# A change to a kernel

A Trainium2 kernel in raw Bass. Each change is traced through the code before it is run; then its result is given, and at the end why.

## The inputs

From the reference program:

~~~python
kernel_name = 'mk_hybrid_d1_jaxref_r4_621779'
_drawn_inputs = setup_inputs
def setup_inputs(seed: int=0):
    np.random.seed(seed)
    _w = jnp.asarray
    def _L0_attn_a_setup():
        import jax, jax.numpy as jnp
        import numpy as np
        NUM_HEADS = 16
        HIDDEN = 256
        HEAD_DIM = HIDDEN // NUM_HEADS
        GROUP_SIZE = 64
        def _attention(q, k, v, head_dim):
            scores = jnp.einsum('bghqd,bghkd->bghqk', q, k) / head_dim ** 0.5
            w = jax.nn.softmax(scores, axis=-1)
            return jnp.einsum('bghqk,bghkd->bghqd', w, v)
        key = jax.random.key(seed)
        k1, k2, k3 = jax.random.split(key, 3)
        hidden_states = jax.random.normal(k1, (2, 2048, HIDDEN), dtype=jnp.float32)
        w_qkv = jax.random.normal(k2, (3 * HIDDEN, HIDDEN), dtype=jnp.float32) * 0.02
        b_qkv = jax.random.normal(k3, (3 * HIDDEN,), dtype=jnp.float32) * 0.02
        return {'hidden_states': hidden_states, 'w_qkv': w_qkv, 'b_qkv': b_qkv}
    _L0_attn_a_in = _L0_attn_a_setup()
    def _L0_attn_b_setup():
        import jax, jax.numpy as jnp
        import numpy as np
        HIDDEN = 256
        HEADS = 16
        BATCH = 2
        SEQ = 512
        key = jax.random.key(seed)
        k1, k2, k3 = jax.random.split(key, 3)
        x = jax.random.normal(k1, (BATCH, SEQ, HIDDEN), dtype=jnp.float32)
        w_qkv = jax.random.normal(k2, (3 * HIDDEN, HIDDEN), dtype=jnp.float32)
        w_o = jax.random.normal(k3, (HIDDEN, HIDDEN), dtype=jnp.float32)
        return {'x': x, 'w_qkv': w_qkv, 'w_o': w_o}
    _L0_attn_b_in = _L0_attn_b_setup()
    def _L0_ffn_setup():
        import jax, jax.numpy as jnp
        import numpy as np
        key = jax.random.key(seed)
        k1, k2, k3, k4 = jax.random.split(key, 4)
        B, T, M = (4, 512, 256)
        E, F = (16, 1024)
        x = jax.random.normal(k1, (B, T, M), dtype=jnp.float32) * 0.02
        Wg = jax.random.normal(k2, (M, E), dtype=jnp.float32) * 0.02
        w1 = jax.random.normal(k3, (E, M, F), dtype=jnp.float32) * 0.02
        w2 = jax.random.normal(k4, (E, F, M), dtype=jnp.float32) * 0.02
        return {'x': x, 'Wg': Wg, 'w1': w1, 'w2': w2}
    _L0_ffn_in = _L0_ffn_setup()
    _d = {'L0_attn_a_hidden_states': _L0_attn_a_in['hidden_states'], 'L0_attn_a_w_qkv': _L0_attn_a_in['w_qkv'], 'L0_attn_a_b_qkv': _L0_attn_a_in['b_qkv'], 'L0_attn_b_w_qkv': _L0_attn_b_in['w_qkv'], 'L0_attn_b_w_o': _L0_attn_b_in['w_o'], 'L0_ffn_Wg': _L0_ffn_in['Wg'], 'L0_ffn_w1': _L0_ffn_in['w1'], 'L0_ffn_w2': _L0_ffn_in['w2']}
    _x0 = _d['L0_attn_a_hidden_states']
    _d['L0_attn_a_hidden_states'] = jax.random.normal(jax.random.fold_in(jax.random.key(seed), 1), (16, 1024, 256), dtype=_x0.dtype)
    del _x0
    return _d
def setup_inputs(seed=0):
    import zlib
    import numpy as np
    out = dict(_drawn_inputs(seed))
    spreads = {}
    factors = {}
    for name, (base, spread) in spreads.items():
        noise = np.random.default_rng([zlib.crc32(name.encode()), seed]).standard_normal(out[name].shape)
        drawn = base * np.exp(spread * noise) if base else spread * noise
        out[name] = jnp.asarray(drawn.astype(out[name].dtype))
    for name, factor in factors.items():
        out[name] = (out[name] * factor).astype(out[name].dtype)
    return out
~~~

## The kernel

This version passes the check below. Parts that the changes do not touch are left out, as marked.

~~~python
from contextlib import ExitStack
import concourse.bass as bass
from concourse import mybir
ALU = mybir.AluOpType
ACT = mybir.ActivationFunctionType
AX_X = mybir.AxisListType.X
F32 = mybir.dt.float32
F32R = mybir.dt.float32r
BF16 = mybir.dt.bfloat16
U32 = mybir.dt.uint32
EPS = 1e-5
def tools(nc, ctx, stage):
    own = []
    def sb(name, shape, dt):
        return ctx.enter_context(nc.sbuf_tensor(f"{stage}_{name}", shape, dt))
    def ps(name, shape):
        return ctx.enter_context(nc.psum_tensor(f"{stage}_{name}", shape, F32))
    def sem(name):
        own.append(nc.alloc_semaphore(f"{stage}_{name}"))
        return own[-1]
# ... lines 21 to 30 left out
def after(eng, sem, value):
    if isinstance(value, int) and value <= 0:
        return
    eng.wait_ge(sem, value)
# ... lines 35 to 45 left out
    def __init__(self, eng, sem, per, before=0):
        self.eng, self.sem, self.per, self.before, self.n = eng, sem, per, before, 0
# ... lines 48 to 62 left out
class Shared:
# ... lines 64 to 77 left out
    def settle(self, eng):
        eng.sem_inc(self.settled, 1)
def window_attention_stage(nc, T, x, wT, bias, att):
    N, D = x.shape
    G = 512
    NG = N // G
    H, HD, W = 16, 16, 32
# ... lines 85 to 87 left out
    with ExitStack() as ctx:
        sb, ps, sem = tools(nc, ctx, "a")
# ... lines 90 to 102 left out
        O = [sb(f"o{s}", [128, H, HD], F32) for s in range(2)]
# ... lines 104 to 109 left out
        rden = sb("rden", [128, H], F32)
# ... lines 111 to 119 left out
        psO = ps("psO", [128, 4, 128])
# ... lines 121 to 126 left out
        s_done, s_shifted, p_ready, pc_ready = sem("s_done"), sem("s_shifted"), sem("p_ready"), sem("pc_ready")
        pt_ready = sem("pt_ready")
        pv_done, oT_ready, turned = sem("pv_done"), sem("oT_ready"), sem("turned")
        o_ready, o_used, dve_seq, pool_seq = sem("o_ready"), sem("o_used"), sem("dve_seq"), sem("pool_seq")
        first_keys_ready = sem("first_keys_ready")
        var_ready = sem("var_ready")
        mx_ready, rden_ready = sem("mx_ready"), sem("rden_ready")
# ... lines 134 to 139 left out
        def _(sp):
# ... lines 141 to 143 left out
            sp.dma_start(b_v[:], bias[2 * D:3 * D].rearrange("(o d) -> o d", o=1).broadcast_to([128, D])).then_inc(w_loaded, 16)
# ... lines 145 to 161 left out
        def _(pool):
# ... lines 163 to 174 left out
            for s in range(2):
                nc.gpsimd.memset(VA[s][:, :, :, HD:HD + 1], 1.0).then_inc(set_up, 1)
            pool.wait_ge(w_loaded, 48)
            def inverse_deviation(g):
                pool.wait_ge(stats_ready, g + 1)
                T.settle(pool)
                after(pool, xn_ready, g)
                T.settle(pool)
                nc.gpsimd.tensor_scalar(var_eps[:], mv[:, :, 1], EPS, None, ALU.add).then_inc(var_ready, 1)
                pool.wait_ge(var_ready, g + 1)
                T.settle(pool)
                nc.gpsimd.tensor_tensor(rstd[:], var_eps[:], exponent[:], ALU.pow).then_inc(rstd_ready, 1)
            def spread_weights(n, b):
                pool.wait_ge(pc_ready, n + 1)
                T.settle(pool)
                after(pool, pv_done, n - 1)
                T.settle(pool)
                for w in range(4):
# ... lines 193 to 195 left out
                    T.settle(pool)
            def add_bias(g, s, i, t):
                pool.wait_ge(o_ready, 4 * g + t + 1)
                T.settle(pool)
                if t == 0:
                    after(pool, att_stored[s], 32 * i)
                    T.settle(pool)
                nc.gpsimd.tensor_tensor(AT[s][:, t, :].rearrange("p (a j d) -> p j a d", a=2, d=HD), O[t % 2][:].rearrange("p (j a) d -> p j a d", a=2),
                                        b_v[:].rearrange("p (j a d) -> p j a d", a=2, d=HD), ALU.add).then_inc(o_used, 1)
                pool.wait_ge(o_used, 4 * g + t + 1)
                T.settle(pool)
# ... lines 207 to 224 left out
        def _(act):
            act.wait_ge(set_up, 2)
            def split_hi(g):
                act.wait_ge(xT_done, g + 1)
                after(act, proj_done, 8 * g)
                nc.scalar.activation(xhi[:], psT[:], ACT.Copy).then_inc(hi_ready, 1)
            def take(g, s, part):
# ... lines 232 to 239 left out
                else:
                    if part == 4:
                        after(act, pv_done, 4 * (g - 1))
                    last = nc.scalar.activation(VA[s][:, part - 4, :, 0:HD], src[:, 0:D].rearrange("p (h d) -> p h d", h=H), ACT.Copy)
                last.then_inc(proj_taken, 1)
            def spread_keys(g, s, heads):
# ... lines 246 to 248 left out
                for h in range(*heads):
                    last = nc.scalar.activation(KBD[s][:, 0, :, h, :], KT[:, 0, :].rearrange("p (w k) -> p w k", w=NW), ACT.Copy,
# ... lines 251 to 253 left out
            def exps(n, b):
                act.wait_ge(s_shifted, n + 1)
                nc.scalar.activation(PR[b][:], PR[b][:], ACT.Exp, scale=HD ** -0.5).then_inc(p_ready, 1)
            def take_values(n, b):
                act.wait_ge(pv_done, n + 1)
                after(act, turned, n - 1)
                nc.scalar.activation(OT[b][:], psO[:], ACT.Copy).then_inc(oT_ready, 1)
# ... lines 261 to 301 left out
        def _(dve):
# ... lines 303 to 312 left out
            def variances(g):
                dve.wait_ge(dve_seq, g + 1)
                T.settle(dve)
                after(dve, rstd_ready, g)
                T.settle(dve)
# ... lines 318 to 320 left out
            def normal_tokens(g, s):
                dve.wait_ge(rstd_ready, g + 1)
                after(dve, xT_done, g - 1)
                for t in range(4):
                    last = nc.vector.tensor_scalar(XN[s][:, t, :], X[s][:, t, :], mv[:, t, 0:1], rstd[:, t:t + 1],
                                                   ALU.subtract, ALU.mult)
# ... lines 327 to 330 left out
            def spread_keys(g, s, heads):
# ... lines 332 to 334 left out
                for h in range(*heads):
                    last = nc.vector.tensor_scalar(KBD[s][:, 1, :, h, :], KT[:, 1, :].rearrange("p (w k) -> p w k", w=NW), head_mask[:, h:h + 1], None, ALU.mult)
                if heads[1] == 8:
                    last.then_inc(keys_ready, 1)
            def softmax(n, b):
# ... lines 340 to 343 left out
                nc.vector.tensor_tensor(PR[b][:], psS[b][:], mx[:].unsqueeze(2).broadcast_to([128, H, W]), ALU.subtract).then_inc(s_shifted, 1)
            def weights_by_key(n, b):
                dve.wait_ge(p_ready, n + 1)
                after(dve, pt_ready, 4 * (n - 1))
                nc.vector.transpose(PC[b][:], PR[b][:]).then_inc(pc_ready, 1)
            def divide(n, b):
                dve.wait_ge(turned, n + 1)
                nc.vector.reciprocal(rden[:].rearrange("p (c h) -> p c h", c=4), psX[:, :, :, HD]).then_inc(rden_ready, 1)
                dve.wait_ge(rden_ready, n + 1)
                after(dve, o_used, n - 1)
                nc.vector.tensor_tensor(O[b][:].rearrange("p (c h) d -> p c h d", c=4), psX[:, :, :, 0:HD],
                                        rden[:].rearrange("p (c h) -> p c h", c=4).unsqueeze(3).broadcast_to([128, 4, 4, HD]), ALU.mult).then_inc(o_ready, 1)
# ... lines 356 to 385 left out
        def _(pe):
# ... lines 387 to 418 left out
            def values(g, s, t):
                n = 4 * g + t
                if t == 0:
                    pe.wait_ge(proj_taken, 8 * g + 8)
                pe.wait_ge(pt_ready, 4 * n + 4)
                after(pe, oT_ready, n)
                for c in range(4):
                    for h in range(4):
                        last = nc.tensor.matmul(psO[32 * h:32 * h + 32, c, :], VA[s][:, t, 4 * c + h, :], PT[t % 2][:, 4 * c + h, :],
                                                start=True, stop=True)
                last.then_inc(pv_done, 1)
            def turn(n, b):
                pe.wait_ge(oT_ready, n + 1)
                after(pe, o_ready, n)
# ... lines 433 to 438 left out
            def group(g, s, i):
                for t in range(4):
# ... lines 441 to 452 left out
                    if t > 0:
                        values(g, s, t - 1)
                    elif not (isinstance(g, int) and g == 0):
                        values(g - 1, 1 - s, 3)
# ... lines 457 to 461 left out
            values(NG - 1, 1, 3)
# ... lines 463 to 471 left out
def routing_stage(nc, T, R, stage, x, Wg, att=None, x_out=None):
    N, D = x.shape
    E, C, CH = R.E, R.C, R.columns
    TI = 8
    G = 128 * TI
    NG = N // G
# ... lines 478 to 486 left out
    with ExitStack() as ctx:
        sb, ps, sem = tools(nc, ctx, stage)
# ... lines 489 to 535 left out
        psE = ps("psE", [128, G // 4])
# ... lines 537 to 575 left out
        def _(pool):
# ... lines 577 to 593 left out
            def inverse_deviation(q):
                pool.wait_ge(stats_ready, q + 1)
                after(pool, xn_ready, q - 1)
                nc.gpsimd.tensor_scalar(minus_mean[:], mv[:, :, 0], -1.0, None, ALU.mult)
# ... lines 598 to 601 left out
                nc.gpsimd.tensor_tensor(shift[q % 2][:], minus_mean[:], rstd[q % 2][:], ALU.mult).then_inc(shift_ready, 1)
            def entries(g):
# ... lines 604 to 606 left out
                for v in range(2):
                    nc.gpsimd.tensor_tensor(entry[s][:, :, v], onehot[s][:].unsqueeze(3).broadcast_to([128, TI, E, CE]),
                                            what[s][:, v].unsqueeze(2).broadcast_to([128, TI, E, CE]), ALU.mult).then_inc(entry_ready, 1)
# ... lines 610 to 615 left out
        def _(act):
            def normalise(q):
                act.wait_ge(shift_ready, q + 1)
                after(act, xT_done, q - 1)
                for t in range(TI):
                    last = nc.scalar.activation(XN[q % 2][:, t, :], XO[q % 3][:, t, :], ACT.Identity,
                                                bias=shift[q % 2][:, t:t + 1], scale=rstd[q % 2][:, t:t + 1])
                last.then_inc(xn_ready, 1)
            def take_transposed(q):
                act.wait_ge(xT_done, q + 1)
                after(act, by_expert_done, q - 1)
                nc.scalar.activation(xT[q % 2][:], psT[:], ACT.Copy).then_inc(xT_ready, 1)
            def take_by_expert(q):
                act.wait_ge(by_expert_done, q + 1)
                after(act, logits_done, q)
                nc.scalar.activation(logits_by_expert[:], psE[:], ACT.Copy).then_inc(by_expert_taken, 1)
            for g in range(-3, NG):
# ... lines 633 to 637 left out
                if here(g + 3):
                    normalise(g + 3)
# ... lines 640 to 642 left out
        def _(dve):
# ... lines 644 to 668 left out
            def choose(g, ahead):
                bc = lambda v: v[:].unsqueeze(2).broadcast_to([128, TI, E])
# ... lines 671 to 678 left out
                nc.vector.tensor_tensor(below[:].rearrange("p (j h) e -> p j h e", h=2), by_tile,
                                        halves(mx).unsqueeze(3).broadcast_to([128, TI // 2, 2, E]), ALU.subtract).then_inc(below_ready, 1)
                ahead(1)
                dve.wait_ge(below_ready, g + 1)
                seq.did(nc.vector.scalar_tensor_tensor(out=marks[:], in0=below[:], scalar=0.0,
                                                       in1=rank[:].unsqueeze(1).broadcast_to([128, TI, E]),
                                                       op0=ALU.is_equal, op1=ALU.mult))
# ... lines 686 to 705 left out
            def encode(g):
                s = g % 2
                wide = lambda v: v.unsqueeze(2).broadcast_to([128, TI, CE])
# ... lines 709 to 711 left out
                nc.vector.reciprocal(share[:], total[:]).then_inc(share_ready, 1)
                dve.wait_ge(places_done, g + 1)
                seq.did(nc.vector.tensor_tensor(picked[:], psC[:], onehot[s][:], ALU.mult))
# ... lines 715 to 721 left out
                nc.vector.tensor_tensor(in_column[:], columns[:].unsqueeze(1).broadcast_to([128, TI, CE]), wide(column[:]), ALU.is_equal)
# ... lines 723 to 725 left out
                nc.vector.tensor_tensor(what[s][:, 0], in_column[:], wide(tokens[:, TI * g:TI * g + TI]), ALU.mult)
                nc.vector.tensor_tensor(what[s][:, 1], in_column[:], wide(share[:]), ALU.mult).then_inc(codes_ready, 1)
                after(dve, table_done, g - 1)
                nc.vector.tensor_tensor(in_row[s][:], rows[:].unsqueeze(1).broadcast_to([128, TI, 128]),
                                        place_row[:].unsqueeze(2).broadcast_to([128, TI, 128]), ALU.is_equal).then_inc(in_row_ready, 1)
# ... lines 731 to 751 left out
        def _(pe):
# ... lines 753 to 761 left out
            def by_expert(q):
                pe.wait_ge(xT_ready, q + 1)
                after(pe, by_expert_taken, q)
                for k in range(2):
                    for j in range(4):
                        last = nc.tensor.matmul(psE[32 * j:32 * j + 32, :], wg[:, k, :], xT[q % 2][:, k, G // 4 * j:G // 4 * j + G // 4],
# ... lines 768 to 775 left out
            def places(g):
# ... lines 777 to 781 left out
                nc.tensor.matmul(psC[:, 4:8], ones[:], quads[:, 0:1].broadcast_to([128, 4, E]), start=False, **part)
                nc.tensor.matmul(psC[:].rearrange("p (a b c) e -> p a b c e", a=2, b=2)[:, :, 1], ones[:],
                                 pairs[:].rearrange("p (a b) e -> p a b e", a=2)[:, :, 0].unsqueeze(2).broadcast_to([128, 2, 2, E]), start=False, **part)
                nc.tensor.matmul(psC[:].rearrange("p (m c) e -> p m c e", c=2)[:, :, 1], ones[:],
                                 hot[:].rearrange("p (m c) e -> p m c e", c=2)[:, :, 0], start=False, **part)
                nc.tensor.matmul(psC[:], ones[:], counted[g % 2][:].unsqueeze(1).broadcast_to([128, TI, E]),
# ... lines 788 to 806 left out
def expert_stage(nc, T, R, stage, x, w1, w2):
    N = x.shape[0]
    E, D, F = w1.shape
    C = R.C
    G = 512 if C % 1024 == 0 else C // 2
    TI = G // 128
    NG = E * C // G
    NF = F // 128
    with ExitStack() as ctx:
        sb, ps, sem = tools(nc, ctx, stage)
# ... lines 817 to 837 left out
        psE = [ps(f"psE{s}", [128, 4, D]) for s in range(2)]
# ... lines 839 to 867 left out
        def _(pool):
            def gather(g, q, step=None):
# ... lines 870 to 872 left out
                T.settle(pool)
                after(pool, y_ready, g - 3)
                T.settle(pool)
                for t in range(TI):
                    if step is not None:
                        pool.wait_ge(h_hi_ready, step + t)
                        T.settle(pool)
                    nc.gpsimd.indirect_dma_start(XG[q][:, t, :], None, x, bass.IndirectOffsetOnAxis(ap=index[q][:, t:t + 1], axis=0),
                                                 bounds_check=N - 1, oob_is_err=False).then_inc(gathered[q], 16)
            def scatter(g, s, q):
                pool.wait_ge(y_ready, g + 1)
                T.settle(pool)
# ... lines 885 to 899 left out
        def _(act):
# ... lines 901 to 903 left out
            def split_x_hi(g, s):
                act.wait_ge(xT_done, g + 1)
                after(act, h_done, NF * (g - 1))
                nc.scalar.activation(xhi[s][:], psT[:, :, 0:G], ACT.Copy).then_inc(hi_ready, 1)
            def split_w_hi(s, e, c):
# ... lines 909 to 912 left out
                nc.scalar.activation(quarter(hi[s], part), quarter(raw, part), ACT.Copy).then_inc(hi_written, 1)
# ... lines 914 to 932 left out
        def _(dve):
# ... lines 934 to 941 left out
            def gather_statistics(g):
                dve.wait_ge(measured, g + 1)
                after(dve, std_ready, g)
                T.settle(dve)
# ... lines 946 to 948 left out
            def normalise(g, q):
                dve.wait_ge(std_ready, g + 1)
                nc.vector.reciprocal(rstd[:], std[:]).then_inc(rstd_ready, 1)
                dve.wait_ge(rstd_ready, g + 1)
                after(dve, xT_done, g)
                for t in range(TI):
                    last = nc.vector.tensor_scalar(XN[:, t, :], XG[q][:, t, :], mv[:, t, 0:1], rstd[:, t:t + 1], ALU.subtract, ALU.mult)
                last.then_inc(xn_ready, 1)
# ... lines 957 to 964 left out
            def add_outputs(g, s, e, q):
                dve.wait_ge(h_used, NF * g + NF)
                after(dve, scattered[s], 16 * TI * e)
                for t in range(TI):
                    last = nc.vector.scalar_tensor_tensor(out=Y[s][:, t, :], in0=psE[s][:, t, :], scalar=gate[q][:, t:t + 1],
                                                          in1=XG[q][:, t, :], op0=ALU.mult, op1=ALU.add)
# ... lines 971 to 977 left out
            normalise(0, 0)
# ... lines 979 to 983 left out
            def group(g, s, e, ws, q, turn):
                for f in range(NF):
# ... lines 986 to 998 left out
                    if f == 3 and next_is_there(g):
                        normalise(g + 1, (q + 1) % 4)
# ... lines 1001 to 1007 left out
        def _(pe):
# ... lines 1009 to 1024 left out
            def down(g, s, e, ws, f):
# ... lines 1026 to 1030 left out
                for t in range(TI):
                    tok = slice(128 * t, 128 * t + 128)
                    last = three_pass(nc, psE[s][:, t, :], [(h_hi[f % 2][:, tok], h_lo[f % 2][:, tok], w2_hi[ws][:, f, :], w2_lo[ws][:, f, :])],
# ... lines 1034 to 1047 left out
def projection_stage(nc, T, stage, x, wT, qk, v):
    N, D = x.shape
    G = 512
    NG = N // G
    H, HD = 16, 16
# ... lines 1053 to 1055 left out
    with ExitStack() as ctx:
        sb, ps, sem = tools(nc, ctx, stage)
# ... lines 1058 to 1063 left out
        VA = [sb(f"va{s}", [128, H, 4, HD + 1], F32) for s in range(2)]
# ... lines 1065 to 1108 left out
        def _(pool):
            for s in range(2):
                nc.gpsimd.memset(VA[s][:, :, :, HD:HD + 1], 1.0).then_inc(set_up, 1)
        @block.scalar
        def _(act):
# ... lines 1114 to 1117 left out
            def split_hi(g, s):
                act.wait_ge(xT_done, g + 1)
                after(act, v_done, 2 * g - 2)
                nc.scalar.activation(xhi[s][:], psT[:], ACT.Copy).then_inc(hi_ready, 1)
# ... lines 1122 to 1124 left out
            def group(g, s, i):
                after(act, qkv_stored[s], 80 * i)
                for c in range(4):
                    act.wait_ge(qk_done, 4 * g + c + 1)
                    nc.scalar.activation(QKH[s][:, c, :], psQ[c % 2][:], ACT.Copy, scale=D ** -0.5).then_inc(qk_hi_ready, 1)
                    if c == 2 and next_is_there(g):
                        split_hi(g + 1, 1 - s)
                for c in range(2):
                    act.wait_ge(v_done, 2 * g + c + 1)
                    nc.scalar.activation(VA[s][:, :, 2 * c:2 * c + 2, 0:HD].rearrange("p h t d -> p t h d"),
                                         psV[c][:].rearrange("p t (h d) -> p t h d", h=H), ACT.Copy, scale=D ** -0.5).then_inc(v_ready, 1)
# ... lines 1136 to 1139 left out
        def _(dve):
# ... lines 1141 to 1149 left out
            def gather_statistics(g):
                dve.wait_ge(measured, g + 1)
                after(dve, std_ready, g)
                T.settle(dve)
# ... lines 1154 to 1156 left out
            def normalise(g, s):
                dve.wait_ge(std_ready, g + 1)
                nc.vector.reciprocal(rstd[:], std[:]).then_inc(rstd_ready, 1)
                dve.wait_ge(rstd_ready, g + 1)
                after(dve, xT_done, g - 1)
                for t in range(4):
                    last = nc.vector.tensor_scalar(XN[s][:, t, :], X[s][:, t, :], mv[:, t, 0:1], rstd[:, t:t + 1],
                                                   ALU.subtract, ALU.mult)
                last.then_inc(xn_ready, 1)
# ... lines 1166 to 1168 left out
            for g in range(2):
# ... lines 1170 to 1173 left out
                if g == 0:
                    normalise(0, 0)
            def group(g, s, i):
                for c in range(4):
                    dve.wait_ge(qk_hi_ready, 4 * g + c + 1)
                    nc.vector.scalar_tensor_tensor(out=QKL[s][:, c, :], in0=psQ[c % 2][:], scalar=D ** -0.5,
                                                   in1=QKH[s][:, c, :].bitcast(F32), op0=ALU.mult, op1=ALU.subtract).then_inc(qk_lo_ready, 1)
                    if c == 0 and next_is_there(g):
                        normalise(g + 1, 1 - s)
# ... lines 1183 to 1214 left out
                                                                for k in range(2)])
                    last.then_inc(v_done, 1)
            groups(pe, NG, group)
def attention_stage(nc, T, stage, x, qk, v, woT, out):
    N, D = x.shape
    S = 1024
    B = N // S
    H, HD = 16, 16
    PB = H // 2
    NP = B * PB
    KC = S // 128
    QROW, MROW = 48, 50
    NG = 21
    OUT_SCALE = S / float(S - 1) ** 0.5 * S ** -0.5 * D ** -0.5
    xb = x.rearrange("(b p q c) d -> b c q p d", q=4, c=2, p=128)
    ob = out.rearrange("(b q c p) d -> b c q p d", q=4, c=2, p=128)
    qkp = qk.rearrange("r (u x) d n -> u x r d n", x=2)
    vp = v.rearrange("b p s (u x) k w -> u b p s (x k w)", x=2)
    with ExitStack() as ctx:
        sb, ps, sem = tools(nc, ctx, stage)
        Q = [sb(f"q{j}", [128, S], F32R) for j in range(4)]
        K = [sb(f"k{j}", [128, S], F32R) for j in range(4)]
        V = [sb(f"v{j}", [128, 2, 2, KC // 2, HD + 1], F32) for j in range(4)]
        P = sb("p", [128, 4 * KC, 512], F32)
        best = [sb(f"best{s}", [128, 2, 2, KC], F32) for s in range(2)]
        mx = [sb(f"mx{s}", [128, 2 * KC], F32) for s in range(2)]
        nm = [sb(f"nm{s}", [2 * KC, 128], F32) for s in range(2)]
        nm_hi = [sb(f"nm_hi{s}", [2 * KC, 128], F32R) for s in range(2)]
# ... lines 1243 to 1248 stand in the diff
        oT_lo = sb("oT_lo", [128, 2, S], F32R)
        X = [sb(f"x{r}", [128, D], F32) for r in range(4)]
        Y = [sb(f"y{r}", [128, D], F32) for r in range(4)]
        w_raw = sb("w_raw", [128, 2, D], F32)
        w_hi = sb("w_hi", [128, 2, D], F32R)
        w_lo = sb("w_lo", [128, 2, D], F32R)
        psM = [ps(f"psM{s}", [128, 2, 512]) for s in range(2)]
        psE = ps("psE", [128, 3, 512])
        psO = ps("psO", [128, 512])
        w_loaded, w_hi_ready, w_ready, ones_ready = sem("w_loaded"), sem("w_hi_ready"), sem("w_ready"), sem("ones_ready")
        qkv_loaded = [sem(f"qkv_loaded{j}") for j in range(4)]
        max_loaded = [sem(f"max_loaded{j}") for j in range(4)]
        x_loaded = [sem(f"x_loaded{r}") for r in range(4)]
        y_stored = [sem(f"y_stored{r}") for r in range(4)]
        m_done, m_taken, mx_ready, mT_done = sem("m_done"), sem("m_taken"), sem("mx_ready"), sem("mT_done")
        nm_ready, nm_hi_ready, nm_lo_ready = sem("nm_ready"), sem("nm_hi_ready"), sem("nm_lo_ready")
# ... lines 1265 to 1277 stand in the diff
            return isinstance(p, int) and p <= 0
        def batches(pair):
            for b in range(B):
                for pb in range(PB):
                    pair(b * PB + pb, pb, b)
        def ahead(pp, pb, i):
            return (pp + 1, (pb + 1) % 4, i + LEAD) if i < KC - LEAD else (pp + 2, (pb + 2) % 4, i + LEAD - KC)
        def turn_of(pp, pb, b, n):
            return b * 2 + (pb + n) // 4
        def turned_unit(pp, pb):
            return pp - 4, (pb + 4) % 8 // 4, pb % 4
        def out_unit(pp, pb, b):
            return pp - 9, (b - 1, pb - 1) if pb > 0 else (b - 2, PB - 1)
        def has_turned(pp):
            return not (isinstance(pp, int) and pp < 4)
        def has_out(pp):
            return not (isinstance(pp, int) and pp < 9)
        @block.sync
        def _(sp):
            def load_pair(pp, j):
                for a in range(2):
                    r = 64 * a
                    sp.dma_start(Q[j][r:r + 32, :].bitcast(F32), row(qkp, pp)[a, 0:2]).then_inc(qkv_loaded[j], 16)
                    sp.dma_start(Q[j][r + 32:r + 48, :].bitcast(F32), row(qkp, pp)[a, 0]).then_inc(qkv_loaded[j], 16)
                    sp.dma_start(K[j][r:r + 16, :].bitcast(F32), row(qkp, pp)[a, 2]).then_inc(qkv_loaded[j], 16)
                    sp.dma_start(K[j][r + 16:r + 48, :].bitcast(F32), row(qkp, pp)[a, 2:4]).then_inc(qkv_loaded[j], 16)
                sp.dma_start(V[j][:].rearrange("p s x k w -> p s (x k w)"), vp[pp % PB, pp // PB]).then_inc(qkv_loaded[j], 16)
            def load_max(pp, j):
                sp.wait_ge(nm_lo_ready, pp + 1)
                for a in range(2):
                    r = 64 * a + QROW
                    sp.dma_start(Q[j][r:r + 1, :].bitcast(F32), nm_hi[j % 2][KC * a:KC * a + KC, :].bitcast(F32)).then_inc(max_loaded[j], 16)
                    sp.dma_start(Q[j][r + 1:r + 2, :].bitcast(F32), nm_lo[j % 2][KC * a:KC * a + KC, :].bitcast(F32)).then_inc(max_loaded[j], 16)
            def load_x(b, n):
                sp.dma_start(X[n % 4][:], row(xb, b)[n // 4, n % 4]).then_inc(x_loaded[n % 4], 16)
            def store_out(u, b, n):
                sp.wait_ge(y_ready, u + 1)
                T.settle(sp)
# ... lines 1316 to 1318 left out
                elif there(b + 1, B):
# ... lines 1320 to 1327 left out
            def pair(pp, pb, b):
                if there(pp + 3):
                    after(sp, e_done, pp * NG)
                    T.settle(sp)
                    after(sp, pv_done, pp * KC)
                    T.settle(sp)
# ... lines 1334 to 1340 left out
            store_out(NP - 9, B - 2, PB - 1)
            for n in range(PB):
                store_out(PB * B - PB + n, B - 1, n)
            for r in range(4):
                sp.wait_ge(y_stored[r], 32 * B)
        @block.gpsimd
        def _(pool):
            for j in range(4):
                for a in range(2):
                    last = nc.gpsimd.memset(K[j][64 * a + 32:64 * a + 64, :].bitcast(F32), 1.0)
                last.then_inc(ones_ready, 1)
            def split_max(p, j, turn_before):
                s = j % 2
                pool.wait_ge(nm_ready, p + 1)
                after(pool, max_loaded[(j + 2) % 4], turn_before * 64)
                T.settle(pool)
                nc.gpsimd.tensor_copy(nm_hi[s][:], nm[s][:]).then_inc(nm_hi_ready, 1)
                pool.wait_ge(nm_hi_ready, p + 1)
                nc.gpsimd.tensor_tensor(nm_lo[s][:], nm[s][:], nm_hi[s][:].bitcast(F32), ALU.subtract).then_inc(nm_lo_ready, 1)
            def split_out(u, slot, k, m, b):
                span = slice(256 * m, 256 * m + 256)
                pool.wait_ge(xo_taken, u + 1)
                T.settle(pool)
                after(pool, wo_done, PB * (b - 1) + 2 * m + 2)
                T.settle(pool)
                nc.gpsimd.tensor_copy(oT_hi[:, k, span], oT[slot][:]).then_inc(xo_hi_ready, 1)
                pool.wait_ge(xo_hi_ready, u + 1)
                T.settle(pool)
                nc.gpsimd.tensor_tensor(oT_lo[:, k, span], oT[slot][:], oT_hi[:, k, span].bitcast(F32), ALU.subtract).then_inc(xo_lo_ready, 1)
            def add_x(u, b, n):
                pool.wait_ge(x_loaded[n % 4], 16 * (2 * b + n // 4) + 16)
                T.settle(pool)
# ... lines 1373 to 1389 stand in the diff
            for n in range(PB):
                add_x(PB * B - PB + n, B - 1, n)
        @block.scalar
        def _(act):
            act.wait_ge(w_loaded, 16)
            nc.scalar.activation(w_hi[:], w_raw[:], ACT.Copy).then_inc(w_hi_ready, 1)
            def take_max(p, j):
                act.wait_ge(mT_done, p + 1)
                after(act, nm_lo_ready, p - 1)
                nc.scalar.activation(nm[j % 2][:], psE[0:2 * KC, 2, 0:128], ACT.Copy, scale=-1.0).then_inc(nm_ready, 1)
            def exps(pp, g):
                u, n = GROUPS[g]
                act.wait_ge(e_done, NG * pp + g + 1)
                if (u + n - 1) % 4 < n:
                    after(act, pv_done, KC * (pp - 1) + (u + n - 1) // 4 + 1)
                src = psE[:, 0:2, :] if n == 2 else psE[:, 2:3, :]
                nc.scalar.activation(P[:, u:u + n, :], src, ACT.Exp, scale=HD ** -0.5).then_inc(p_ready, 1)
            def take_values(p):
# ... lines 1408 to 1413 stand in the diff
                nc.scalar.activation(oT[slot][:], bank[:, 128:384], ACT.Copy).then_inc(xo_taken, 1)
            def scale_y(u, b, n, bank):
                act.wait_ge(wo_done, u + 1)
                after(act, y_stored[n % 4], 16 * (2 * b + n // 4))
                nc.scalar.activation(Y[n % 4][:], bank[:, 0:256], ACT.Copy, scale=OUT_SCALE).then_inc(y_scaled, 1)
            take_max(0, 0)
            def pair(pp, pb, b):
# ... lines 1421 to 1426 stand in the diff
                    if g == MAX_AT and there(pp + 1):
                        take_max(pp + 1, (pb + 1) % 4)
                    if g == MAX_AT and has_turned(pp):
                        take_out(pp - 4, pb % 2, psE[:, 2, :])
# ... lines 1431 to 1436 stand in the diff
            for n in range(PB):
                scale_y(PB * B - PB + n, B - 1, n, psE[:, (n + 1) % 3, :])
        @block.vector
        def _(dve):
            def maximum(mp, j, qt, h):
                dve.wait_ge(m_done, 16 * mp + 2 * qt + h + 1)
                nc.vector.reduce_max(best[j % 2][:, h, :, qt], psM[h][:], AX_X).then_inc(m_taken, 1)
                if qt == KC - 1 and h == 1:
                    dve.wait_ge(m_taken, 16 * mp + 16)
# ... lines 1446 to 1460 stand in the diff
            dve.wait_ge(w_hi_ready, 1)
            nc.vector.tensor_tensor(w_lo[:], w_raw[:], w_hi[:].bitcast(F32), ALU.subtract).then_inc(w_ready, 1)
            def pair(pp, pb, b):
                for i in range(KC):
                    mp, j, qt = ahead(pp, pb, i)
# ... lines 1466 to 1475 stand in the diff
                if qt == 0 and h == 0:
                    pe.wait_ge(qkv_loaded[j], (turn + 1) * 144)
                after(pe, m_taken, 16 * mp + 2 * qt + h - 1)
                for a in (lead, 1 - lead):
                    r = slice(64 * a, 64 * a + QROW)
                    last = nc.tensor.matmul(psM[h][:, a, :], Q[j][r, 128 * qt:128 * qt + 128], K[j][r, 512 * h:512 * h + 512],
                                            start=True, stop=True)
                last.then_inc(m_done, 1)
            def max_rows(p, j):
                pe.wait_ge(mx_ready, p + 1)
                nc.tensor.transpose(psE[0:2 * KC, 2, 0:128], mx[j % 2][:], T.ident[:]).then_inc(mT_done, 1)
            def scores_by_key(pp, j, turn, g):
                u0, n = GROUPS[g]
                if g == 0:
                    pe.wait_ge(max_loaded[j], (turn + 1) * 64)
                after(pe, p_ready, NG * pp + (g - 1 if g >= 2 else (0 if g == 0 else -1)))
                for u in range(u0, u0 + n):
                    kc, half, a = u // 4, u // 2 % 2, u % 2
                    r = slice(64 * a, 64 * a + MROW)
                    last = nc.tensor.matmul(psE[:, u - u0 if n == 2 else 2, :], K[j][r, 128 * kc:128 * kc + 128],
                                            Q[j][r, 512 * half:512 * half + 512], start=True, stop=True)
                last.then_inc(e_done, 1)
# ... lines 1498 to 1504 stand in the diff
                                                P[:, 4 * kc + 2 * (q // 2) + a, 256 * (q % 2):256 * (q % 2) + 256],
                                                start=kc == 0 and a == 0, stop=kc == KC - 1, skip_group_check=True)
                last.then_inc(pv_done, 1)
            def turn_values(p):
                pe.wait_ge(oT_ready, p + 1)
                for c in range(4):
                    last = nc.tensor.transpose(psO[:, 128 * c:128 * c + 128], OT[:, 128 * c:128 * c + 128], T.ident[:])
                last.then_inc(t_done, 1)
            def turn_out(k, m, needed, bank):
                pe.wait_ge(o_ready, needed)
                for t in range(2):
                    last = nc.tensor.transpose(bank[:, 128 + 128 * t:256 + 128 * t], O[:, 2 * m + t, 128 * k:128 * k + 128], T.ident[:])
                last.then_inc(xo_done, 1)
            def project_out(b, n, bank):
                if b == 0 and n == 0:
                    pe.wait_ge(w_ready, 1)
                pe.wait_ge(xo_lo_ready, PB * b + 5 + n // 2)
                tok = slice(128 * n, 128 * n + 128)
                three_pass(nc, bank[:, 0:256], [(oT_hi[:, k, tok], oT_lo[:, k, tok], w_hi[:, k, :], w_lo[:, k, :])
                                                for k in range(2)]).then_inc(wo_done, 1)
            for m in range(2 * (KC + LEAD)):
                scores_by_query(m // 16, m // 16, 0, m % 16 // 2, m % 2)
                if m == 20:
                    max_rows(0, 0)
            pe.wait_ge(nm_ready, 1)
            pe.wait_ge(values_clear, 1)
            def pair(pp, pb, b):
                def query(m, g):
                    mp, mj, qt = ahead(pp, pb, m // 2)
                    if there(mp):
                        scores_by_query(mp, mj, turn_of(pp, pb, b, 1 if m // 2 < KC - LEAD else 2), qt, m % 2,
                                        (GROUPS[g][0] + GROUPS[g][1]) % 2)
                def key(g):
                    if g == OUT_AT and has_out(pp):
                        pe.wait_ge(y_scaled, pp - 8)
                    if g == MAX_AT and there(pp + 1):
                        pe.wait_ge(nm_ready, pp + 2)
                    if g == MAX_AT and has_turned(pp):
                        pe.wait_ge(xo_taken, pp - 3)
                    scores_by_key(pp, pb % 4, turn_of(pp, pb, b, 0), g)
                def last_values(kc):
                    if not first(pp):
                        values(pp - 1, (pb - 1) % 4, kc)
                def output():
                    if has_out(pp):
                        pe.wait_ge(p_ready, NG * pp + OUT_AT - 1)
                        u, (ub, n) = out_unit(pp, pb, b)
                        project_out(ub, n, psE[:, 2, :])
                def turns():
                    pe.wait_ge(p_ready, NG * pp + MAX_AT - 1)
                    if has_turned(pp):
                        u, k, m = turned_unit(pp, pb)
# ... lines 1557 to 1573 stand in the diff
            turn_values(NP - 1)
            pe.wait_ge(m_taken, 16 * NP)
            pe.wait_ge(p_ready, NG * NP)
            for m in range(4):
                turn_out(1, m, NP, psM[m // 2][:, m % 2, :])
            project_out(B - 2, PB - 1, psE[:, 0, :])
            for n in range(PB):
                pe.wait_ge(y_scaled, max(0, PB * B - PB + n - 2))
                project_out(B - 1, n, psE[:, (n + 1) % 3, :])
def hybrid_kernel(nc, x, wqkv_aT, bqkv_a, wqkv_bT, woT, wg, w1, w2, out):
    N, D = x.shape
    H, S = 16, 1024
    NH = N // S * H
    def scratch(name, shape, dt=F32):
        return nc.dram_tensor(f"scratch_{name}", shape, dt, kind="Internal").ap()
    att, x1 = scratch("att", [N // S, 2, S, D // 2]), scratch("x1", [N, D])
    qk, v = scratch("qk", [4, NH, 16, S]), scratch("v", [N // S, 128, 2, H, 4, 17])
    with ExitStack() as ctx:
        T = Shared(nc, ctx)
        R = Router(nc, ctx, N)
        window_attention_stage(nc, T, x, wqkv_aT, bqkv_a, att)
        routing_stage(nc, T, R, "r1", x, wg, att, x1)
        expert_stage(nc, T, R, "e1", x1, w1, w2)
        projection_stage(nc, T, "cp", x1, wqkv_bT, qk, v)
        attention_stage(nc, T, "at", x1, qk, v, woT, out)
        routing_stage(nc, T, R, "r2", out, wg)
        expert_stage(nc, T, R, "e2", out, w1, w2)
def kernel(L0_attn_a_hidden_states, L0_attn_a_w_qkv, L0_attn_a_b_qkv, L0_attn_b_w_qkv, L0_attn_b_w_o, L0_ffn_Wg,
           L0_ffn_w1, L0_ffn_w2):
    import numpy as np
    import concourse.bacc as bacc
    from concourse.bass_utils import run_bass_kernel_spmd
    shape = L0_attn_a_hidden_states.shape
    arrays = {
        "x": np.ascontiguousarray(L0_attn_a_hidden_states).reshape(-1, shape[-1]),
        "wqkv_aT": np.ascontiguousarray(np.asarray(L0_attn_a_w_qkv).T),
        "bqkv_a": np.ascontiguousarray(L0_attn_a_b_qkv),
# ... lines 1611 to 1622 left out
~~~

## The check

Each version is built for the chip and then run in the instruction-level simulator with its race detector on. The run must end, and the outputs must be finite and agree with the reference within bounds. A version can fail by a data race, a semaphore race, a deadlock, NaN or inf, wrong values, a read of memory that it has not written, or a refusal by the build. The simulator fills memory that was never written with NaN and refuses most reads of bytes that still belong to an earlier tile. The race detector takes semaphore waits and drains, with what follows from them, as order. Queue order serves between TensorE's matmuls and transposes, except in the row-tile case below; on another engine it does not order a compute instruction's write after an earlier compute instruction's read, whatever the distance. It also counts as data races, when nothing orders them, two engines on one PSUM bank and 32-partition quadrant, reads included; two matmuls from different row tiles of one tiling mode into one bank and quadrant; and two Pool instructions in which different Q7 cores both read or both write the same 16 partitions, the cores being counted from each operand's start partition. A wait on an engine's compute instruction covers its earlier compute instructions. Most reads of SBUF or PSUM bytes last written under another tensor's name are refused, padding included.

## Change 1, to the kernel above

~~~diff
--- before.py
+++ after.py
@@ -1243,6 +1243,7 @@
         nm_lo = [sb(f"nm_lo{s}", [2 * KC, 128], F32R) for s in range(2)]
         OT = sb("oT", [128, 512], F32)
         rden = sb("rden", [128, 2, KC], F32)
+        TV = sb("tv", [128, 2, KC, 32], F32)
         O = sb("o", [128, KC, D], F32)
         oT = [sb(f"ofT{s}", [128, 256], F32) for s in range(2)]
         oT_hi = sb("oT_hi", [128, 2, S], F32R)
@@ -1265,13 +1266,13 @@
         e_done, p_ready, pv_done = sem("e_done"), sem("p_ready"), sem("pv_done")
         oT_ready, t_done, o_ready, rden_ready = sem("oT_ready"), sem("t_done"), sem("o_ready"), sem("rden_ready")
         xo_done, xo_taken, xo_hi_ready, xo_lo_ready = sem("xo_done"), sem("xo_taken"), sem("xo_hi_ready"), sem("xo_lo_ready")
-        values_clear = sem("values_clear")
+        values_clear, tv_ready = sem("values_clear"), sem("tv_ready")
         wo_done, y_scaled, y_ready = sem("wo_done"), sem("y_scaled"), sem("y_ready")
         block = ctx.enter_context(nc.Block())
         GROUPS = [(3 * g // 2, 2) if g % 2 == 0 else ((3 * g + 1) // 2, 1) for g in range(NG)]
         HOLDS = [next(g for g in range(NG) if GROUPS[g][0] + GROUPS[g][1] > u) for u in range(4 * KC)]
         LEAD = 6
-        OUT_AT, MAX_AT, VALUES_AT, NORM_AT = 9, 13, 4, 5
+        OUT_AT, MAX_AT, VALUES_AT, NORM_AT = 9, 13, 6, 8
         def there(p, end=NP):
             return not (isinstance(p, int) and p >= end)
         def first(p):
@@ -1373,17 +1374,27 @@
                 pool.wait_ge(y_scaled, u + 1)
                 T.settle(pool)
                 nc.gpsimd.tensor_tensor(Y[n % 4][:], Y[n % 4][:], X[n % 4][:], ALU.add).then_inc(y_ready, 1)
+            def normalise(p, pb, b):
+                pool.wait_ge(rden_ready, p + 1)
+                if pb % 4 == 0:
+                    after(pool, xo_taken, PB * b + pb - 4)
+                T.settle(pool)
+                nc.gpsimd.tensor_tensor(O[:, :, 32 * pb:32 * pb + 32].rearrange("p t (a d) -> p a t d", a=2), TV[:, :, :, 0:HD],
+                                        rden[:].unsqueeze(3).broadcast_to([128, 2, KC, HD]), ALU.mult).then_inc(o_ready, 1)
             split_max(0, 0, 0)
             def pair(pp, pb, b):
                 if has_out(pp):
                     u, (ub, n) = out_unit(pp, pb, b)
                     add_x(u, ub, n)
+                if not first(pp):
+                    normalise(pp - 1, (pb - 1) % PB, b if pb > 0 else b - 1)
                 if there(pp + 1):
                     split_max(pp + 1, (pb + 1) % 4, turn_of(pp, pb, b, -1) + 1 if not first(pp) else 0)
                 if has_turned(pp):
                     u, k, m = turned_unit(pp, pb)
                     split_out(u, pb % 2, k, m, b if pb >= 4 else b - 1)
             batches(pair)
+            normalise(NP - 1, PB - 1, B - 1)
             for m in range(4):
                 split_out(NP - 4 + m, m % 2, 1, m, B - 1)
             add_x(NP - 9, B - 2, PB - 1)
@@ -1408,6 +1419,10 @@
                 act.wait_ge(pv_done, KC * p + KC)
                 after(act, t_done, p)
                 nc.scalar.activation(OT[:], psO[:], ACT.Copy).then_inc(oT_ready, 1)
+            def take_turned(p):
+                act.wait_ge(t_done, p + 1)
+                after(act, o_ready, p)
+                nc.scalar.activation(TV[:], psO[:].rearrange("p (a t w) -> p a t w", a=2, t=KC), ACT.Copy).then_inc(tv_ready, 1)
             def take_out(u, slot, bank):
                 act.wait_ge(xo_done, u + 1)
                 after(act, xo_lo_ready, u - 1)
@@ -1421,6 +1436,8 @@
                 for g in range(NG):
                     if g == VALUES_AT and not first(pp):
                         take_values(pp - 1)
+                    if g == NORM_AT and not first(pp):
+                        take_turned(pp - 1)
                     if g == OUT_AT and has_out(pp):
                         u, (ub, n) = out_unit(pp, pb, b)
                         scale_y(u, ub, n, psE[:, 2, :])
@@ -1431,6 +1448,7 @@
                     exps(pp, g)
             batches(pair)
             take_values(NP - 1)
+            take_turned(NP - 1)
             for m in range(4):
                 take_out(NP - 4 + m, m % 2, psM[m // 2][:, m % 2, :])
             scale_y(NP - 9, B - 2, PB - 1, psE[:, 0, :])
@@ -1446,15 +1464,10 @@
                     after(dve, mT_done, mp - 1)
                     nc.vector.tensor_tensor(mx[j % 2][:], best[j % 2][:, 0].rearrange("p a q -> p (a q)"),
                                             best[j % 2][:, 1].rearrange("p a q -> p (a q)"), ALU.max).then_inc(mx_ready, 1)
-            def normalise(p, pb, b):
-                dve.wait_ge(t_done, p + 1)
-                tv = psO[:].rearrange("p (a t w) -> p a t w", a=2, t=KC)
-                nc.vector.reciprocal(rden[:], tv[:, :, :, HD]).then_inc(rden_ready, 1)
-                dve.wait_ge(rden_ready, p + 1)
-                if pb % 4 == 0:
-                    after(dve, xo_taken, PB * b + pb - 4)
-                nc.vector.tensor_tensor(O[:, :, 32 * pb:32 * pb + 32].rearrange("p t (a d) -> p a t d", a=2), tv[:, :, :, 0:HD],
-                                        rden[:].unsqueeze(3).broadcast_to([128, 2, KC, HD]), ALU.mult).then_inc(o_ready, 1)
+            def inverse_sums(p):
+                dve.wait_ge(tv_ready, p + 1)
+                after(dve, o_ready, p)
+                nc.vector.reciprocal(rden[:], TV[:, :, :, HD]).then_inc(rden_ready, 1)
             nc.vector.memset(psO[:], 0.0).then_inc(values_clear, 1)
             for m in range(2 * (KC + LEAD)):
                 maximum(m // 16, m // 16, m % 16 // 2, m % 2)
@@ -1466,10 +1479,10 @@
                     for h in range(2):
                         if there(mp):
                             maximum(mp, j, qt, h)
-                        if 2 * i + h == NORM_AT and not first(pp):
-                            normalise(pp - 1, (pb - 1) % PB, b if pb > 0 else b - 1)
+                        if 2 * i + h == 8 and not first(pp):
+                            inverse_sums(pp - 1)
             batches(pair)
-            normalise(NP - 1, PB - 1, B - 1)
+            inverse_sums(NP - 1)
         @block.tensor
         def _(pe):
             def scores_by_query(mp, j, turn, qt, h, lead=0):
@@ -1498,7 +1511,7 @@
             def values(pp, j, kc):
                 pe.wait_ge(p_ready, NG * pp + HOLDS[4 * kc + 3] + 1)
                 if kc == 0:
-                    after(pe, o_ready, pp)
+                    after(pe, tv_ready, pp)
                 for a in range(2):
                     for q in range(4):
                         last = nc.tensor.matmul(psO[32 * q:32 * q + HD + 1, 256 * a:256 * a + 256], V[j][:, kc // 4, a, kc % 4, :],
@@ -1557,17 +1570,18 @@
                         turn_out(k, m, PB * b + 4 if pb >= 4 else PB * b, psE[:, 2, :])
                     if there(pp + 1):
                         max_rows(pp + 1, (pb + 1) % 4)
-                key(0), query(0, 0), key(1), last_values(6)
-                key(2), query(1, 2), key(3), last_values(7)
-                query(2, 3), key(4), key(5), query(3, 5), key(6), query(4, 6), key(7)
+                key(0), key(1), last_values(6)
+                key(2), query(0, 2), key(3), last_values(7)
+                key(4), query(1, 4), key(5), query(2, 5), key(6), query(3, 6), key(7)
                 if not first(pp):
                     turn_values(pp - 1)
-                query(5, 7), key(8), output(), query(6, 8), query(7, 8), key(9), key(10), values(pp, pb % 4, 0)
-                key(11), query(8, 11), key(12), query(9, 12), turns(), values(pp, pb % 4, 1)
-                query(10, 12), key(13), key(14), values(pp, pb % 4, 2)
-                query(11, 14), key(15), query(12, 15), key(16), values(pp, pb % 4, 3)
-                key(17), query(13, 17), key(18), values(pp, pb % 4, 4)
-                key(19), query(14, 19), key(20), query(15, 20), values(pp, pb % 4, 5)
+                query(4, 7), key(8), output(), query(5, 8), query(6, 8), key(9), key(10), values(pp, pb % 4, 0)
+                key(11), query(7, 11), key(12), query(8, 12), turns(), values(pp, pb % 4, 1)
+                query(9, 12), key(13), key(14), values(pp, pb % 4, 2)
+                query(10, 14), key(15), query(11, 15), key(16), values(pp, pb % 4, 3)
+                key(17), query(12, 17), key(18), values(pp, pb % 4, 4)
+                key(19), query(13, 19), key(20), values(pp, pb % 4, 5)
+                query(14, 20), query(15, 20)
             batches(pair)
             for kc in range(6, KC):
                 values(NP - 1, (NP - 1) % 4, kc)
~~~

### Trace

1. Hunks in order.
 - Allocation: `TV` [128,2,8,32] F32 is added in SBUF.
 - Names: semaphore `tv_ready` is added; `VALUES_AT` goes 4→6 and `NORM_AT` 5→8.
 - Pool: `normalise` is added, reading `TV` and `rden`, writing `O` and raising `o_ready`. It runs after `add_x` in each pair and once in the tail.
 - ACT: `take_turned` is added, psO → `TV`, raising `tv_ready`, at g == 8 and in the tail.
 - DVE: `normalise` is replaced by `inverse_sums` (`TV` column 16 → `rden`) at step 8.
 - PE: `values` at kc 0 waits `tv_ready` in place of `o_ready`; the queries move later among the keys.

2. Space. `TV` takes 2·8·32·4 = 2048 bytes a partition. The stage's large tiles are P 65536, Q+K 32768, V 4352, O 8192, oT_hi/lo 16384, X+Y 8192 and weights 6144; with the small ones the total is about 151 KB, against roughly 208 KiB usable. What `Shared` and `Router` hold is left out, but the growth is small. PSUM does not change.

3. Operands.
 - `nc.scalar.activation(TV[:], psO[:].rearrange(...))` reads psO as fp32 in one bank and writes SBUF: legal.
 - The Pool multiply has `O`, `TV` and `rden` as operands, all in SBUF, so the Trainium skill's PSUM rule for GpSimd is kept. Each pattern is the partition plus three free dims, [2,8,16], the same rank as `add_bias`. All start at partition 0, so each Q7 core stays on its own partitions.
 - The reciprocal reads [128,2,8] with step 32 elements and writes `rden` [128,2,8].

4. Are all bytes of `TV` defined? `take_turned` writes all 512 columns. psO was filled by four 128-wide transposes of `OT`, and `OT` was copied from a bank cleared by `memset(psO[:], 0.0)` and later overwritten by finite transposes. Columns 17..31 are finite and go unused. The (a, t, w) view equals the removed `tv` view, so the values keep their places.

5. `TV` dependencies.
 - Write p follows `act.wait_ge(t_done, p + 1)` and `after(act, o_ready, p)`. For p = 5, o_ready ≥ 5 means Pool finished 0..4, and Pool 4 waited `rden_ready` 5, so the DVE read of pair 4 had finished as well.
 - DVE waits `tv_ready` p+1. Does Pool, which never waits on `tv_ready`, race with the ACT write? It waits `rden_ready` p+1, raised by a reciprocal issued after that wait, so the order follows transitively.

6. `rden`: DVE rewrites it after o_ready ≥ p, that is, after Pool's multiply p-1. This is ordered even though reader and writer are now on different engines.

7. `O` being overwritten. At pb = 0 of batch b, Pool waits xo_taken ≥ 8b-4. The k = 0 half was last read by units 8(b-1)..8(b-1)+3, needing 8b-4: equal. At pb = 4 it waits 8b, and the k = 1 half was read by units 8b-4..8b-1: equal. For b = 0 the values are -4 and 0, skipped rightly. The other pb follow on Pool's own queue behind that wait, and the write-after-write chain runs through PE's `o_ready` wait, `xo_done` and `xo_taken`. The batch argument `b if pb > 0 else b - 1` pairs with (pb-1)%8.

8. psO. PE's `values(pp, ..., 0)` needs tv_ready ≥ pp, so ACT has read the transposes of pp-1; a wait on ACT also covers the earlier `take_values`. `turn_values` waits `oT_ready`, so the ACT read before it is finished. DVE touches psO only in the memset, covered by `values_clear`. No two engines meet on the bank.

9. Query order. The list is 0,1,2,...,15, each once. Query m needs maximum m-2 taken. Maxima 0..3 complete pair pp+1, and `turns()` needs mx_ready pp+2: query 3 stands before key 7, so this is met. Each psM bank keeps its row tile (`psM[h][:, a, :]`, a fixing the rows), whatever `lead` is, so no two row tiles share a bank there. psE's order of keys and its waits do not change. The deferred reads of Q/K still precede the next pair's keys on PE, and a slot is reloaded only after later `e_done` counts.

10. Deadlock, middle pair pp = 12 (b = 1, pb = 4). PE reaches key 7 needing exps 5; ACT does exps 5 and then `take_values` at g = 6, needing `last_values(7)`, issued after key 3. PE then runs `turn_values`; ACT at g = 8 needs t_done 12, issued before key 8. `output()` needs exps 7, which stands before `take_turned`. `values(12,..,0)` needs tv_ready 12, and that needs only o_ready 11 from pair 11. `turns()` waits o_ready 12: Pool `normalise(11)` needs `inverse_sums(11)`, after maximum 8. Is query 8 before `turns()`? The line reads `query(8, 12), turns()`, so it is. Pool's earlier `add_x(3)` needs `wo_done` from `output()`, also earlier, then ACT at g = 9.

11. Could Pool's queue hold back `normalise`? `split_out` at pb = 7, m = 3 waits wo_done ≥ 8(b-1)+8, while that pair's output brings only 8(b-1)+7. Pool is therefore held until the next pair's `output()`. That output needs exps 7 and `xo_lo_ready` of older units. ACT's `take_turned` there needs o_ready from the `normalise` that Pool ran before this `split_out`. PE reaches `output()` before `turns()` or `values`, so Pool is released in time. `split_max`, which the next key 0 requires, stands before `split_out`.

12. SP lines 1334-1340 are left out. The visible `store_out` waits `y_ready` from `add_x`, which still leads Pool's pair; its x loads serve later units.

13. First and last trips. At pair 0 all new calls are skipped. At pair 1, the o_ready waits are 0. In the tail PE does values 6, 7 and `turn_values(NP-1)`; ACT runs `take_values`, `take_turned`; DVE `inverse_sums`; Pool `normalise(NP-1)` brings o_ready to NP before its four `split_out`. PE's `turn_out(1, m, NP, ...)` is met. In the last pairs missing queries are skipped by the same `there(mp)` on PE and DVE, while step 8 still runs `inverse_sums`.

14. Semaphores. `o_ready` is raised only by Pool, `rden_ready` only by DVE, `tv_ready` only by ACT; every wait is a monotone count of one engine's increments.

15. Weighing. No fault followed. The riskiest new access is Pool's read of `TV` with no direct wait on ACT; `pool.wait_ge(rden_ready, p + 1)` behind `dve.wait_ge(tv_ready, p + 1)` closes it. The queue coupling of step 11 is next and resolves. The forecast is a pass.

Verdict before the run: it passes the check (chance of passing: 90 in 100).

### Result

The version deadlocked.

~~~text
DeadlockException: Deadlock detected!
simulate(): machine quiescent with 33 timeline(s) still parked — deadlock:
  core 0 I-13594: parked on SemWait { wait: SyncWait { sync_type: semaphore, id: 144, ant_name: Some("at_y_ready"), wait_mode: sem_ge_imm, wait_value: Some(120), wait_reg: None }, receive_overhead_ns: 0 }
  core 0 I-16390: parked on SemWait { wait: SyncWait { sync_type: semaphore, id: 142, ant_name: Some("at_wo_done"), wait_mode: sem_ge_imm, wait_value: Some(120), wait_reg: None }, receive_overhead_ns: 8 }
  core 0 I-24743: parked on SemWait { wait: SyncWait { sync_type: semaphore, id: 136, ant_name: Some("at_xo_done"), wait_mode: sem_ge_imm, wait_value: Some(125), wait_reg: None }, receive_overhead_ns: 4 }
  core 0 I-54896: parked on SemWait { wait: SyncWait { sync_type: semaphore, id: 134, ant_name: Some("at_o_ready"), wait_mode: sem_ge_imm, wait_value: Some(128), wait_reg: None }, receive_overhead_ns: 29 }
  core 0 I-54913: parked 
~~~

## Trying a fix

The message, cut at its fifth entry, shows `at_o_ready` at 128, `at_xo_done` at 125, `at_wo_done` at 120 and `at_y_ready` at 120. In pair 127 Pool's `split_out` has u = 123, m = 3, b = 15, so it waits for `wo_done` 8·14 + 6 + 2 = 120. That pair's `output()` is unit 118 and brings 119; the 120th is PE's tail `project_out(B - 2, PB - 1, ...)`. PE stands before it at `turn_out`, needing `o_ready` 128. Change 1 put the multiply that brings 128 in Pool's tail, behind that `split_out`: a cycle. ACT's `xo_done` 125 and SP's `y_ready` 120 only follow. Step 11 saw this coupling for middle pairs, not the tail. The repair tried here issues projection 119 before the `o_ready` wait. Reordering PE keeps Pool's multiply and every wait; no other printed tail call has this slip.

~~~diff
--- before.py
+++ after.py
@@ -1589,7 +1589,7 @@
             pe.wait_ge(m_taken, 16 * NP)
             pe.wait_ge(p_ready, NG * NP)
+            project_out(B - 2, PB - 1, psE[:, 0, :])
             for m in range(4):
                 turn_out(1, m, NP, psM[m // 2][:, m % 2, :])
-            project_out(B - 2, PB - 1, psE[:, 0, :])
             for n in range(PB):
                 pe.wait_ge(y_scaled, max(0, PB * B - PB + n - 2))
~~~

The moved projection needs `xo_lo_ready` 112 + 5 + 3 = 120, supplied by pair 123's `split_out`, and follows the `p_ready` wait, so its psE bank is free. It brings `wo_done` to 120; Pool finishes unit 123 and runs `normalise(NP - 1, ...)`, which releases `turn_out`. Bank 0 is next written at n = 2, behind `y_scaled` 120. No space or count changes. The remaining risk is a race that the deadlock hid in the new Pool and ACT path; the traced chains close it. Chance of passing: 90 in 100.

The patched version passed the check.

The run confirms that the cycle is gone and that the check finds no further fault; the patched version was not run on a chip. The patch cures the fault: it adds no wait and keeps all of change 1, giving up only the old tail order of the four `turn_out` calls before one projection. Pool could be mended instead, by placing the last `normalise` ahead of pair 127's `split_out`; that was not run.

## Why change 1 failed

The rule comes from the code: each engine's instruction stream stops at an unmet wait, whatever stands behind it. Before the change these lines were safe because DVE did the last multiply, and DVE's queue holds no wait for a projection. A chip would hang too (not run); the Trainium skill's page on debugging hangs lists unsatisfiable semaphore waits as a cause.

The trace in hindsight. Step 11 found the decisive coupling but closed it with "Pool is therefore held until the next pair's `output()`". It assumed that a next pair always exists. For pb = 7 in the last batch there is none.

Step 13 then stated "Pool `normalise(NP-1)` brings o_ready to NP before its four `split_out`" and "`turn_out(1, m, NP, ...)` is met". It looked at the calls after `normalise` and omitted the `split_out` of pair 127 in front of it. It also never placed the tail's `project_out` in PE's order. Putting b = 15 into step 11's own formula and reading PE's printed tail from top to bottom would have shown the cycle before the run. Step 15's "resolves" repeats the error.

To carry over. When work that raises a semaphore moves to another engine's queue, list the waits ahead of it on that queue, with real counts, for the first, a middle and the last loop trip and for the tail. Then find each awaited increment in the order of the engine that makes it, and follow the waits in front of that increment until it is clear that none leads back to the moved work.
